# A change to a kernel

A Trainium2 kernel in raw Bass. Each change is traced through the code before it is run; then its result is given, and at the end why.

## The inputs

From the reference program:

~~~python
kernel_name = 'mk_gnn_preln_d2_gnn_r16_6fbc54'
~~~

The reference program's inputs, by name, type and shape:

~~~text
x: float32 [6250, 64]
src: int32 [200000]
dst: int32 [200000]
edge_attr_16: float32 [200000, 16]
L0_gnn_Wl1: float32 [64, 64]
L0_gnn_Wr1: float32 [64, 64]
L0_gnn_a1: float32 [4, 16]
L0_gnn_b1: float32 [64]
L0_gnn_Wl2: float32 [64, 64]
L0_gnn_Wr2: float32 [64, 64]
L0_gnn_a2: float32 [4, 16]
L0_gnn_b2: float32 [64]
L0_gnn_Wl3: float32 [64, 64]
L0_gnn_Wr3: float32 [64, 64]
L0_gnn_a3: float32 [4, 16]
L0_gnn_b3: float32 [64]
L1_gnn_W_edge: float32 [64, 16]
L1_gnn_b_edge: float32 [64]
L1_gnn_W1: float32 [64, 64]
L1_gnn_b1: float32 [64]
L1_gnn_gamma: float32 [64]
L1_gnn_beta: float32 [64]
L1_gnn_W2: float32 [64, 64]
L1_gnn_b2: float32 [64]
~~~

## The kernel

This version passes the check below. Parts that the changes do not touch are left out, as marked.

~~~python
from contextlib import ExitStack
import numpy as np
import concourse.bass as bass
from concourse import mybir
ALU = mybir.AluOpType
ACT = mybir.ActivationFunctionType
AX = mybir.AxisListType
F32 = mybir.dt.float32
BF16 = mybir.dt.bfloat16
F32R = mybir.dt.float32r
I16 = mybir.dt.int16
I32 = mybir.dt.int32
P = 128
N, C, H, O = 6250, 64, 4, 16
E, KE = 200000, 16
LAYERS = 3
G = 16
J = 1568
TURNS = J // G
# ... lines 20 to 29 stand in the diff
GB = 7
GROUPS = B // GB
EC = tuple(n * P for n in FETCHED)
HOT = tuple(GB * n for n in EC)
ECX, HOTX = max(EC), max(HOT)
PARTS = 2
# ... lines 36 to 41 left out
V = H * HO
TW = C + H
# ... lines 44 to 52 left out
def build(nc, t):
    with ExitStack() as ctx:
        def sb(name, shape, dt=F32):
            return ctx.enter_context(nc.sbuf_tensor("sb_" + name, shape, dt))
        def sem(name):
            return ctx.enter_context(nc.semaphore(name))
        def two(name):
            return [sem(f"{name}{k}") for k in range(2)]
        xl_table = nc.dram_tensor("xl_table", (NB, TW), F32, kind="Internal").ap()
        xr_table = nc.dram_tensor("xr_table", (NB, C), F32, kind="Internal").ap()
        marks = nc.dram_tensor("marks", (EP + NB, C), F32, kind="Internal").ap()
# ... lines 64 to 71 stand in the diff
        x = sb("x", [P, B, C])
# ... lines 73 to 90 left out
        XL = hot_f[1][:, 0:B * TW].rearrange("p (b r) -> p b r", b=B)
# ... lines 92 to 96 left out
        at = PARTS * B * TW
        staged, staged_code = [], []
# ... lines 99 to 103 left out
        left = wide[:, at:at + GB * TW]
        at += GB * TW
        attr = wide[:, at:at + 4 * P].rearrange("p (k e) -> p k e", k=2)
        assert at + 4 * P <= 2 * NB + 256
# ... lines 108 to 114 stand in the diff
        wa = sb("wa", [C, LAYERS, C])
# ... lines 116 to 150 left out
        xl = sb("xl", [P, 2, G, TW])
        mark = sb("mark", [P, 2, G, C])
# ... lines 153 to 158 left out
        lr = sb("lr", [P, G, C])
# ... lines 160 to 162 left out
        v_in = sb("v_in", [P, V, G1])
# ... lines 164 to 177 stand in the diff
        v_denom = v_turn[:, C:V, :]
        v_lin = v_in[:, 0:C, :]
# ... lines 180 to 182 left out
        pG = ctx.enter_context(nc.psum_tensor("pG", [P, MOST, 512], F32))
        pT, pP = pG[:, 0:2, :], pG[:, 2:4, :]
        pB = ctx.enter_context(nc.psum_tensor("pB", [P, 1536], F32))
        xr = pB[:, 0:C * G].rearrange("p (c g) -> p c g", g=G)
        at = C * G
# ... lines 188 to 197 left out
        at = V
# ... lines 199 to 228 left out
        s_code, s_hot, s_wide = two("code_in"), two("one_hot_built"), two("one_hot_widened")
        s_hot_out, s_hot_in = two("one_hot_stored"), two("one_hot_in")
        s_pg, s_sel, s_rows = two("pe_gathered"), two("rows_selected"), two("rows_copied")
        s_parts = sem("xl_parts_ready")
        s_part_steps, s_pick, s_mask = sem("dve_part_steps"), sem("dve_pick_steps"), sem("pick_masks_ready")
        s_idx, s_mark, s_xl = two("idx_in"), two("mark_in"), two("xl_gathered")
        s_passed = sem("waits_passed")
        s_xr_carried, s_xr_begun = sem("xr_carried"), sem("xr_begun")
        s_same, s_xrin, s_xr, s_added = sem("same_spread"), sem("xr_row_turned"), sem("xr_scanned"), sem("s_added")
# ... lines 238 to 260 left out
        def chain(eng, signal, base=0):
# ... lines 262 to 265 left out
            def last():
# ... lines 267 to 272 stand in the diff
            sp.dma_start(dst_i, t["dst_edges"]).then_inc(s_dst, 16)
# ... lines 274 to 280 left out
            sp.dma_start(lane_no[:, :], t["lane_no"].partition_broadcast(P)).then_inc(s_const, 16)
            sp.dma_start(w_gat[:, :, 0:C], t["w_left"]).then_inc(s_weights, 16)
            sp.dma_start(w_gat[:, :, TW:WW], t["w_right"]).then_inc(s_weights, 16)
            sp.dma_start(a_all[:, :], t["a_rows"].partition_broadcast(P)).then_inc(s_weights, 16)
            sp.dma_start(pe_src, t["src_pe_places"]).then_inc(s_src, 16)
            sp.dma_start(pe_src_r, t["src_pe_edges"]).then_inc(s_src, 16)
            sp.wait_ge(s_zero, 1)
            zeros = node_rows.rearrange("p b c -> p (b c)")
            with sp.Fori(0, J * C // (B * C)) as i:
                sp.dma_start(marks_runs[:, bass.ds(i * (B * C), B * C)], zeros[:, 0:B * C]).then_inc(s_filled, 16)
            sp.dma_start(b_all[:, :], t["b_rows"].partition_broadcast(P)).then_inc(s_late, 16)
# ... lines 292 to 294 left out
            sp.dma_start(be_all[:, :], t["b_edge"].partition_broadcast(P)).then_inc(s_late, 16)
            sp.dma_start(b2_all[:, :], t["b2"].partition_broadcast(P)).then_inc(s_late, 16)
# ... lines 297 to 300 left out
            for part in range(3):
# ... lines 302 to 310 stand in the diff
                sp.dma_start(idx[:, k, :], t["src_edges"][:, k * G:(k + 1) * G]).then_inc(s_idx[k], 16)
            def load_mark(turn, k):
                sp.dma_start(mark[:, k].rearrange("p g c -> p (g c)"),
# ... lines 314 to 328 stand in the diff
                sp.dma_start(state_runs[:, bass.ds(turn * (G * ROW), G * ROW)],
                             turn_out[:, k].rearrange("p g r -> p (g r)")).then_inc(s_stored[k], 16)
# ... lines 331 to 358 stand in the diff
                    sp.dma_start(mark[:, k].rearrange("p g c -> p (g c)"),
                                 marks_runs[:, k * (G * C):(k + 1) * (G * C)]).then_inc(s_mark[k], 16)
            tables_out(0)
            for k in range(2):
                sp.wait_ge(s_hot[k], 1)
# ... lines 364 to 412 stand in the diff
                sp.dma_start(xl_table.rearrange("(p b) c -> p b c", p=P)[:, sl, :], XL[:, sl, :]).then_inc(s_tab_l, 16)
            for k in range(2):
# ... lines 415 to 424 stand in the diff
            for g in range(GROUPS):
# ... lines 426 to 430 left out
        def _(pool):
# ... lines 432 to 443 left out
            def turn_gathers(use, k, blocks):
                pool.wait_ge(s_used[k], use)
                pool.wait_ge(s_idx[k], (use + 1) * 16)
                pool.sem_inc(s_passed, 1)
                for j in blocks:
                    gather(xl[:, k, j, :], xl_table, idx[:, k, j:j + 1]).then_inc(s_xl[k], 16)
            with pool.Fori(0, LAYERS) as l:
# ... lines 451 to 455 left out
                pool.wait_ge(s_tab_r, (l + 1) * (16 * GROUPS))
# ... lines 457 to 463 stand in the diff
                pool.wait_ge(s_stored[1], (l + 1) * (16 * PAIRS))
# ... lines 465 to 479 left out
        def share(k, q):
            lo, hi = SHARES[k][q]
# ... lines 482 to 487 left out
        def _(pe):
# ... lines 489 to 494 left out
            def pe_gather(copied, q, k, n=TW):
                pe.wait_ge(s_rows[q], copied)
                pe.sem_inc(s_passed, 1)
                if q and n == TW:
                    pe.wait_ge(s_pg[0], copied + 1)
                    pe.sem_inc(s_passed, 1)
                lo, hi, bank = share(k, q)
                for a in range(lo, hi):
                    for m in range(GB):
                        for part in range(PARTS):
                            rows = xl_part[part][:, m * GB * TW:(m + 1) * GB * TW].rearrange("p (b c) -> p b c", b=GB)
                            product = pe.matmul(pG[:, bank + a - lo, 0:GB * n], hot[k][:, m, a * P:(a + 1) * P], rows[:, :, 0:n],
                                                start=(m == 0 and part == 0), stop=(m == GB - 1 and part == PARTS - 1))
                product.then_inc(s_pg[q], 1)
# ... lines 509 to 516 left out
            def attention_layer(l, first):
# ... lines 518 to 533 left out
                if first:
                    pe.wait_ge(s_rank, 1)
                    pe.matmul(pB[:, 512:513], next_lane[:, :], ranks_f[:, 0, B - 1:B], start=True, stop=True).then_inc(s_rank, 1)
                    pe.wait_ge(s_fix_map, 1)
# ... lines 538 to 549 stand in the diff
                pe.transpose(pT[0:V, 0, P:2 * P], fin_m[:].rearrange("p o h -> p (o h)"), ident[:, :]).then_inc(s_finT, 1)
# ... lines 551 to 561 left out
            pe.wait_ge(s_parts, (LAYERS + 1) * GROUPS)
# ... lines 563 to 571 stand in the diff
                    for q in range(2):
                        for half in range(2):
                            rows = slice(half * 64, half * 64 + 64)
# ... lines 575 to 583 stand in the diff
# ... lines 584 to 612 left out
        def _(act):
            def copy(out, in_):
                return act.activation(out, in_, ACT.Copy)
# ... lines 616 to 622 left out
# ... lines 623 to 633 stand in the diff
                act.wait_ge(s_xr, scanned)
                copy(same_c[:, :, 1:G], same[:, bass.ds(turn, 1), 2:G1].to_broadcast([P, C, G - 1])).then_inc(s_same, 1)
            def spread_neg(turn):
# ... lines 637 to 643 stand in the diff
                act.wait_ge(s_pg[q], used)
                act.sem_inc(s_passed, 1)
                lo, hi, bank = share(k, q)
                copy(hot[k][:, :, lo * P:hi * P], staged[k][:, :, lo * P:hi * P]).then_inc(s_wide[q], 1)
            def widen_both(ready, filled, used, k, n=TW):
# ... lines 649 to 665 stand in the diff
            def hand_out_first(first_done, k):
                act.wait_ge(s_first_sums, first_done)
                copy(turn_out[:, k, :, 0:SUMS[2]], s_run[:, 0:SUMS[2], 1:G1].rearrange("p v g -> p g v"))
            def hand_out(all_done, k, lo=0):
                act.wait_ge(s_sums, all_done)
                copy(turn_out[:, k, :, lo:V], s_run[:, lo:V, 1:G1].rearrange("p v g -> p g v")).then_inc(s_out, 1)
            def hand_out_linear(all_done, stored, turn, k):
                act.wait_ge(s_sums, all_done)
                act.wait_ge(s_stored[k], stored)
                rows = turn_out[:, k].rearrange("p g r -> p (g r)")[:, 0:G * C]
                copy(rows.rearrange("p (g c) -> p g c", g=G), lin_run[:, :, 1:G1].rearrange("p c g -> p g c")).then_inc(s_out, 1)
                act.wait_ge(s_out, all_done)
                act.dma_start(agg_runs[:, bass.ds(turn * (G * C), G * C)], rows).then_inc(s_stored[k], 16)
# ... lines 679 to 682 left out
            def sums_carry():
                copy(v_in[:, :, 0:1], s_run[:, :, G:G1])
            def attention_turn(l, i, k, fresh=False, ahead=3):
# ... lines 686 to 691 stand in the diff
                    copy(xr_carry[:, :].unsqueeze(2), xr[:, :, G - 1:G]).then_inc(s_xr_carried, 1)
# ... lines 693 to 700 left out
                else:
                    act.wait_ge(s_xr_carried, l * (TURNS - 1) + turn + 1)
                    act.sem_inc(s_passed, 1)
# ... lines 704 to 718 stand in the diff
                else:
                    sums_carry()
                    hand_out_max(use * 16, k)
# ... lines 722 to 724 left out
            def attention_layer(l, fresh):
                for g in range(GROUPS):
                    act.wait_ge(s_hT, l * GROUPS + (g + 1))
                    copy(hT[:, 0:4, :], pT[0:C, 0, :].rearrange("p (i q) -> p i q", i=4))
                    copy(hT[:, 4:GB, :], pT[0:C, 1, 0:3 * P].rearrange("p (i q) -> p i q", i=3)).then_inc(s_hTc, 1)
                    act.wait_ge(s_pp, l * GROUPS + (g + 1))
                    for lo, both in ((0, pG[:, 2, 0:3 * WW]), (3, pG[:, 3, 0:3 * WW]), (6, pB[:, 0:WW])):
                        both = both.rearrange("p (i q) -> p i q", q=WW)
                        n = both.shape[1]
                        copy(XL[:, g * GB + lo:g * GB + lo + n, :], both[:, :, 0:TW])
                        ins = copy(XR[:, g * GB + lo:g * GB + lo + n, :], both[:, :, TW:WW])
                    ins.then_inc(s_xlxr, 1)
# ... lines 737 to 767 stand in the diff
                    for k in range(2):
                        attention_turn(l, i, k, fresh=fresh)
                for ahead in (3, 2, 1, 0):
# ... lines 771 to 779 left out
            def low_part(g):
                act.wait_ge(s_left, g + 1)
                copy(xl_part[1][:, g * GB * TW:(g + 1) * GB * TW], left).then_inc(s_parts, 1)
            for g in range(GROUPS):
# ... lines 784 to 791 left out
                copy(xl_part[0][:, g * GB * TW:(g + 1) * GB * TW], XL[:, sl, :].rearrange("p b c -> p (b c)")).then_inc(s_high, 1)
            low_part(GROUPS - 1)
            def relu_rows(turn, turn_all):
                act.wait_ge(s_sums, turn_all)
                copy(same_part.rearrange("p (c g) -> p c g", g=G1), same[:, bass.ds(turn, 1), :].to_broadcast([P, LIN_SUMS[1], G1]))
                copy(v_lin[:, :, 0:1], lin_run[:, :, G:G1]).then_inc(s_same, 1)
                act.wait_ge(s_lin, turn + 1)
                act.activation(v_lin[:, :, 1:G1], s[:].rearrange("p g c -> p c g"), ACT.Relu).then_inc(s_lin_relu, 1)
            def linear_turn(i, k, first=False, last=False):
# ... lines 801 to 821 stand in the diff
# ... lines 822 to 833 left out
            for g in range(GROUPS):
                act.wait_ge(s_zT, g + 1)
                copy(zT[:, g * GB * P:(g * GB + 4) * P], pT[0:C, 0, :])
                copy(zT[:, (g * GB + 4) * P:(g + 1) * GB * P], pT[0:C, 1, 0:3 * P]).then_inc(s_zTc, 1)
# ... lines 838 to 852 left out
        def _(dve):
# ... lines 854 to 979 left out
            def build_one_hot(built, k):
                dve.wait_ge(s_code[k], (built + 1) * 16)
                dve.sem_inc(s_passed, 1)
                ts(staged[k].rearrange("p m e -> p (m e)"), staged_code[k], code_no[:, 0:1], None, ALU.is_equal).then_inc(s_hot[k], 1)
            def select_stage(k, q, stage, width=TW):
                lo, hi, bank = share(k, q)
                n = (3, 2, 1)[stage] * width
                at = (4, 2, 1)[stage] * width
                rows = pG[:, bank:bank + hi - lo, :]
                return dve.copy_predicated(rows[:, :, 0:n], over(pick_turn[:, k, stage, lo:hi], n), rows[:, :, at:at + n])
            def select_rows(gathered, masked, selects, k, q, width=TW):
                dve.wait_ge(s_mask, masked)
                dve.sem_inc(s_passed, 1)
                dve.wait_ge(s_pg[q], gathered)
                dve.sem_inc(s_passed, 1)
                select_stage(k, q, 0, width).then_inc(s_pick, 1)
                dve.wait_ge(s_pick, selects * 2 + 1)
                dve.sem_inc(s_passed, 1)
                select_stage(k, q, 1, width).then_inc(s_pick, 1)
                dve.wait_ge(s_pick, selects * 2 + 2)
                dve.sem_inc(s_passed, 1)
                select_stage(k, q, 2, width).then_inc(s_sel[q], 1)
            def cut_parts(g, base):
                done, last, steps = chain(dve, s_part_steps, base + g * 2)
                src = XL[:, g * GB:(g + 1) * GB, :].rearrange("p b c -> p (b c)")
# ... lines 1005 to 1008 left out
            def begin_xr(turn_all, turn, k, carried):
                dve.wait_ge(s_xrin, turn_all + 1)
# ... lines 1011 to 1022 left out
            def linear_sums(turn_all):
                dve.wait_ge(s_out, turn_all)
                for lo, hi in zip(LIN_SUMS[:-2], LIN_SUMS[1:-1]):
                    scan_sums(same_part, lo, hi)
                scan_sums(same_part, LIN_SUMS[-2], LIN_SUMS[-1]).then_inc(s_sums, 1)
            def attention_turn(l, i, k, last=False, build=False):
# ... lines 1029 to 1039 stand in the diff
                e_turn = e_in[:, 0, :, 1:G1]
                done(red(e_turn.rearrange("p h g -> p g h"), lr[:].rearrange("p g (h o) -> p g h o", h=H), AX.X, ALU.add)); steps_done()
                done(tt(e_turn, e_turn, xl[:, k, :, C:TW].rearrange("p g h -> p h g"), ALU.add)); steps_done()
# ... lines 1043 to 1049 left out
                if last:
# ... lines 1051 to 1053 left out
                    dve.wait_ge(s_used[k], use + 1)
# ... lines 1055 to 1058 left out
                    scan_sums(f_flat, SUMS[1], SUMS[2]).then_inc(s_first_sums, 1)
# ... lines 1060 to 1069 stand in the diff
                    dve.wait_ge(s_v, turn_all)
                    tt(v_g[:].rearrange("p g (h o) -> p g h o", h=H), xl_heads, weights, ALU.mult).then_inc(s_used[k], 1)
                    dve.wait_ge(s_pick, picks + 1)
                    dve.sem_inc(s_passed, 1)
                    select_stage(1 - k, 0, 1).then_inc(s_pick, 1)
                    begin_xr(turn_all + 1, bass.ds(turn + 1, 1), 1 - k, l * (TURNS - 1) + turn + 1)
                    dve.wait_ge(s_pick, picks + 2)
# ... lines 1077 to 1085 stand in the diff
                    dve.wait_ge(s_v, turn_all + 1)
                    dve.wait_ge(s_out, turn_all)
                    scan_sums(f_flat, SUMS[0], SUMS[1])
                    dve.wait_ge(s_pick, picks + 3)
# ... lines 1090 to 1092 left out
                    dve.wait_ge(s_pick, picks + 4)
# ... lines 1094 to 1098 left out
            def attention_layer(l, build, nodes=True):
                for g in range(GROUPS):
                    dve.wait_ge(s_xlxr, l * GROUPS + (g + 1))
                    cut_parts(g, l * (2 * GROUPS))
# ... lines 1103 to 1110 stand in the diff
                dve.sem_inc(s_passed, 1)
# ... lines 1112 to 1118 stand in the diff
                attention_turn(l, PAIRS - 2, 0, build=build)
# ... lines 1120 to 1131 left out
            def fix_group(l, g, n=V):
# ... lines 1133 to 1137 left out
                dve.copy_predicated(node_rows[:, sl, 0:n], over(fix_mask[:, sl].bitcast(I32), n), pF[:, :, 0:n]).then_inc(s_fixed, 1)
# ... lines 1139 to 1168 left out
            def node_groups(l):
                cp(row_p, b_all[:, bass.ds(l * C, C)])
                done, last, steps = chain(dve, s_node, l * K_NODE)
                for g in range(GROUPS):
# ... lines 1173 to 1180 left out
                    ts(h[:, sl, :], h[:, sl, :], floor_all[:, bass.ds(l, 1)], None, ALU.max).then_inc(s_h, 1)
# ... lines 1182 to 1193 left out
            def left_part(g):
                dve.wait_ge(s_high, g + 1)
                dve.wait_ge(s_parts, LAYERS * GROUPS + g)
                src = XL[:, g * GB:(g + 1) * GB, :].rearrange("p b c -> p (b c)")
                tt(left, src, xl_part[0][:, g * GB * TW:(g + 1) * GB * TW].bitcast(F32), ALU.subtract).then_inc(s_left, 1)
# ... lines 1199 to 1226 left out
            left_part(GROUPS - 1)
# ... lines 1228 to 1243 stand in the diff
                dve.sem_inc(s_used[k], 1)
# ... lines 1245 to 1306 left out
def kernel(**inputs):
# ... lines 1308 to 1313 left out
    src = np.zeros(EP, np.int32)
# ... lines 1315 to 1318 left out
    dst[-1] = N + 1
# ... lines 1320 to 1325 stand in the diff
        "dst_edges": dst[1:1 + EP].reshape(P, J),
        "dst_before": dst[0:EP].reshape(P, J),
        "dst_next_run": dst[1 + J::J].reshape(P, 1),
# ... lines 1329 to 1337 left out
# ... lines 1338 to 1345 stand in the diff
        "run_no": (np.arange(P, dtype=np.float32) * J).reshape(P, 1),
        "lane_no": np.arange(P, dtype=np.float32),
# ... lines 1348 to 1354 left out
~~~

## The check

Each version is built for the chip and then run in the instruction-level simulator with its race detector on. The run must end, and the outputs must be finite and agree with the reference within bounds. A version can fail by a data race, a semaphore race, a deadlock, NaN or inf, wrong values, a read of memory that it has not written, or a refusal by the build. The simulator fills memory that was never written with NaN and refuses most reads of bytes that still belong to an earlier tile. The race detector takes semaphore waits and drains, with what follows from them, as order. Queue order serves between TensorE's matmuls and transposes, except in the row-tile case below; on another engine it does not order a compute instruction's write after an earlier compute instruction's read, whatever the distance. It also counts as data races, when nothing orders them, two engines on one PSUM bank and 32-partition quadrant, reads included; two matmuls from different row tiles of one tiling mode into one bank and quadrant; and two Pool instructions in which different Q7 cores both read or both write the same 16 partitions, the cores being counted from each operand's start partition. A wait on an engine's compute instruction covers its earlier compute instructions. Most reads of SBUF or PSUM bytes last written under another tensor's name are refused, padding included.

## Change 1, to the kernel above

~~~diff
--- before.py
+++ after.py
@@ -20,10 +20,13 @@
 PAIRS = TURNS // 2
 FETCHED = (4, 5)
 PAIR = sum(FETCHED)
+STEPS = TURNS + 2
+STEP_PAIRS = PAIRS + 1
 MOST = max(FETCHED)
 SHARES = tuple(((0, n - 2), (n - 2, n)) for n in FETCHED)
 SHARE_BANK = (0, MOST - 2)
 GD = tuple(G - n for n in FETCHED)
+AHEAD_AT = tuple(GD[0] - PAIR + k * FETCHED[0] for k in range(2))
 EP = P * J
 B = 49
 NB = P * B
@@ -64,8 +67,8 @@
         state_rows = nc.dram_tensor("state_rows", (EP + 1, ROW), F32, kind="Internal").ap()
         agg_rows = nc.dram_tensor("agg_rows", (EP + 1, C), F32, kind="Internal").ap()
         splitters = nc.dram_tensor("splitters", (SROWS,), I32, kind="Internal").ap()
-        codes = nc.dram_tensor("codes", (TURNS, HOTX), I16, kind="Internal").ap()
-        hots = nc.dram_tensor("hots", (TURNS, P, HOTX), BF16, kind="Internal").ap()
+        codes = nc.dram_tensor("codes", (STEPS, HOTX), I16, kind="Internal").ap()
+        hots = nc.dram_tensor("hots", (STEPS, P, HOTX), BF16, kind="Internal").ap()
         marks_runs = marks[0:EP, :].rearrange("(p j) c -> p (j c)", p=P)
         state_runs = state_rows[0:EP, :].rearrange("(p j) c -> p (j c)", p=P)
         agg_runs = agg_rows[0:EP, :].rearrange("(p j) c -> p (j c)", p=P)
@@ -108,7 +111,7 @@
         ident = sb("ident", [P, P])
         node_no = sb("node_no", [P, B])
         code_no = sb("code_no", [P, 1])
-        pick = sb("pick", [P, 3, PAIRS * PAIR])
+        pick = sb("pick", [P, 3, STEP_PAIRS * PAIR])
         pick_turn = sb("pick_turn", [P, 2, 3, MOST], I32)
         run_no = sb("run_no", [P, 1])
         w_gat = sb("w_gat", [C, LAYERS, WW])
@@ -164,14 +167,14 @@
         v_g = sb("v_g", [P, G, C])
         s_run = sb("s_run", [P, V, G1])
         turn_out = sb("turn_out", [P, 2, G, ROW])
-        pe_src = s[0:TURNS].rearrange("p g c -> p (g c)")[:, 0:ECX].bitcast(I32)
-        pe_tmp = lr[0:TURNS].rearrange("p g c -> p (g c)")[:, 0:ECX]
+        pe_src = s[0:STEPS].rearrange("p g c -> p (g c)")[:, 0:ECX].bitcast(I32)
+        pe_tmp = lr[0:STEPS].rearrange("p g c -> p (g c)")[:, 0:ECX]
         out_flat = turn_out[:].rearrange("p k g r -> p (k g r)")
-        src_r = out_flat[:, 0:3 * PAIRS * PAIR].rearrange("p (a n) -> p a n", a=3)
-        pe_codes = [xl[0:TURNS, 1].rearrange("p g c -> p (g c)")[:, 0:3 * ECX // 2].bitcast(I16),
-                    v_g[0:TURNS].rearrange("p g c -> p (g c)")[:, 0:3 * ECX // 2].bitcast(I16),
-                    out_flat[0:TURNS, 3 * PAIRS * PAIR + 1:3 * PAIRS * PAIR + 1 + ECX // 2].bitcast(I16)]
-        pe_src_r = v_in[:].rearrange("p v g -> p (v g)")[:, 0:PAIRS * PAIR].bitcast(I32)
+        src_r = out_flat[:, 0:3 * STEP_PAIRS * PAIR].rearrange("p (a n) -> p a n", a=3)
+        pe_codes = [xl[0:STEPS, 1].rearrange("p g c -> p (g c)")[:, 0:3 * ECX // 2].bitcast(I16),
+                    v_g[0:STEPS].rearrange("p g c -> p (g c)")[:, 0:3 * ECX // 2].bitcast(I16),
+                    out_flat[0:STEPS, 3 * STEP_PAIRS * PAIR:3 * STEP_PAIRS * PAIR + ECX // 2].bitcast(I16)]
+        pe_src_r = v_in[:].rearrange("p v g -> p (v g)")[:, 0:STEP_PAIRS * PAIR].bitcast(I32)
         src_r_flat = src_r[:, 0, :]
         v_turn = v_in[:, :, 1:G1]
         v_heads = v_turn[:, 0:C, :].rearrange("p (o h) g -> p g h o", h=H)
@@ -267,6 +270,9 @@
                 eng.wait_ge(signal, base + count[0])
             return done, last, count
         K_TURN, K_ENDS, K_NODE = 5, 10, 4 * GROUPS
+        LAYER_ROWS = tuple(16 * (PAIRS * GD[k] - (PAIR, 0)[k]) for k in range(2))
+        def rows_of(l, before, k):
+            return l * LAYER_ROWS[k] + before * (16 * GD[k]) + 16 * (AHEAD_AT[0], GD[1])[k]
         block = ctx.enter_context(nc.Block())
         @block.sync
         def _(sp):
@@ -302,9 +308,9 @@
                 sp.dma_start(codes[:, 3 * part * ECX:min(3 * part + 3, GB) * ECX], pe_codes[part]).then_inc(s_code_out, 16)
             sp.wait_ge(s_code_out, 48)
             sp.wait_ge(s_index, 1)
-            def code_row(turn, k):
+            def code_row(step, k):
                 sp.dma_start(staged_code[k].rearrange("p (m e) -> p m e", m=GB),
-                             codes[bass.ds(turn, 1), :].rearrange("a (m e) -> (a m) e", m=GB)[:, ECX - EC[k]:ECX].partition_broadcast(P)
+                             codes[bass.ds(step, 1), :].rearrange("a (m e) -> (a m) e", m=GB)[:, ECX - EC[k]:ECX].partition_broadcast(P)
                              ).then_inc(s_code[k], 16)
             for k in range(2):
                 code_row(k, k)
@@ -314,15 +320,15 @@
                              marks_runs[:, bass.ds(turn * (G * C), G * C)]).then_inc(s_mark[k], 16)
             def load_attr(turn, k):
                 sp.dma_start(attr[:, k, :], t["attr_t"][bass.ds(turn, 1)].rearrange("a p q -> (a p) q")).then_inc(s_attr[k], 16)
-            def next_idx(gathered, turn, k):
-                sp.wait_ge(s_xl[k], gathered * (16 * GD[k]))
+            def next_idx(l, before, turn, k):
+                sp.wait_ge(s_xl[k], rows_of(l, before, k))
                 sp.sem_inc(s_passed, 1)
                 load_idx(turn, k)
             def load_idx(turn, k):
                 sp.dma_start(idx[:, k, :], t["src_edges"][:, bass.ds(turn * G, G)]).then_inc(s_idx[k], 16)
-            def load_hot(turn, k):
+            def load_hot(step, k):
                 sp.dma_start(staged[k].rearrange("p m e -> p (m e)"),
-                             hots[bass.ds(turn, 1)].rearrange("a p e -> (a p) e")[:, 0:HOT[k]]).then_inc(s_hot_in[k], 16)
+                             hots[bass.ds(step, 1)].rearrange("a p e -> (a p) e")[:, 0:HOT[k]]).then_inc(s_hot_in[k], 16)
             def store_turn(turn_all, turn, k):
                 sp.wait_ge(s_out, turn_all + 1)
                 sp.sem_inc(s_passed, 1)
@@ -331,28 +337,29 @@
             def next_mark(turn_all, ahead, k):
                 sp.wait_ge(s_xr, turn_all + 1)
                 load_mark(ahead, k)
-            def next_hot(turn_all, ahead, k):
-                sp.wait_ge(s_wide[1], turn_all + 2)
+            def next_hot(widened, ahead, k):
+                sp.wait_ge(s_wide[1], widened)
                 sp.sem_inc(s_passed, 1)
                 load_hot(ahead, k)
-            def fresh_hot(built, turn, k):
+            def fresh_hot(built, step, k):
                 sp.wait_ge(s_hot[k], built)
                 sp.sem_inc(s_passed, 1)
-                store_hot(turn, k)
-            def store_hot(turn, k):
-                sp.dma_start(hots[bass.ds(turn, 1)].rearrange("a p e -> (a p) e")[:, 0:HOT[k]], staged[k].rearrange("p m e -> p (m e)")).then_inc(s_hot_out[k], 16)
-            def load_code(stored, widened, turn, k):
+                store_hot(step, k)
+            def store_hot(step, k):
+                sp.dma_start(hots[bass.ds(step, 1)].rearrange("a p e -> (a p) e")[:, 0:HOT[k]], staged[k].rearrange("p m e -> p (m e)")).then_inc(s_hot_out[k], 16)
+            def load_code(stored, widened, step, k):
                 sp.wait_ge(s_hot_out[k], stored * 16)
                 sp.sem_inc(s_passed, 1)
                 sp.wait_ge(s_wide[1], widened)
                 sp.sem_inc(s_passed, 1)
-                code_row(turn, k)
+                code_row(step, k)
             def tables_out(l):
                 for g in range(GROUPS):
                     sl = slice(g * GB, (g + 1) * GB)
                     sp.wait_ge(s_xlxr, l * GROUPS + (g + 1))
                     sp.dma_start(xl_table.rearrange("(p b) c -> p b c", p=P)[:, sl, :], XL[:, sl, :]).then_inc(s_tab_l, 16)
                     sp.dma_start(xr_table.rearrange("(p b) c -> p b c", p=P)[:, sl, :], XR[:, sl, :]).then_inc(s_tab_r, 16)
+            def first_marks(l):
                 sp.wait_ge(s_marked, (l + 1) * (16 * B))
                 sp.sem_inc(s_passed, 1)
                 for k in range(2):
@@ -364,49 +371,56 @@
                 store_hot(k, k)
             for k in range(2):
                 load_code(1, 1 + k, 2 + k, k)
-            fresh_hot(2, 2, 0)
-            next_idx(1, 2, 0)
+            for k in range(2):
+                fresh_hot(2, 2 + k, k)
+                load_code(2, 3 + k, 4 + k, k)
+            fresh_hot(3, 4, 0)
+            first_marks(0)
+            next_idx(0, 0, 2, 0)
             with sp.Fori(0, PAIRS - 3) as i:
                 for k in range(2):
                     next_mark(2 * i + k, 2 * i + (2 + k), k)
-                    fresh_hot(i + (k + 2), 2 * i + (3 + k), 1 - k)
-                    load_code(i + 2, 2 * i + (3 + k), 2 * i + (4 + k), k)
-                    next_idx(i + (1 + k), 2 * i + (3 + k), 1 - k)
+                    fresh_hot(i + (k + 3), 2 * i + (5 + k), 1 - k)
+                    load_code(i + 3, 2 * i + (5 + k), 2 * i + (6 + k), k)
+                    next_idx(0, i + k, 2 * i + (3 + k), 1 - k)
                     store_turn(2 * i + k, 2 * i + k, k)
             for turn in range(TURNS - 6, TURNS):
                 if turn + 2 < TURNS:
                     next_mark(turn, turn + 2, turn % 2)
                 if turn + 3 < TURNS:
-                    fresh_hot((turn + 3) // 2 + 1, turn + 3, (turn + 3) % 2)
+                    fresh_hot((turn + 5) // 2 + 1, turn + 5, (turn + 5) % 2)
                 if turn + 4 < TURNS:
-                    load_code((turn + 4) // 2, turn + 3, turn + 4, turn % 2)
+                    load_code((turn + 6) // 2, turn + 5, turn + 6, turn % 2)
                 if turn + 1 < TURNS:
-                    next_idx((turn + 1) // 2 + 1, (turn + 3) % TURNS, (turn + 1) % 2)
+                    next_idx(0, (turn + 1) // 2, (turn + 3) % TURNS, (turn + 1) % 2)
                 store_turn(turn, turn, turn % 2)
             sp.wait_ge(s_local, 16)
             for k in range(2):
-                sp.wait_ge(s_hot_out[k], 16 * PAIRS)
-                sp.wait_ge(s_wide[1], TURNS - 1 + k)
+                sp.wait_ge(s_hot_out[k], 16 * STEP_PAIRS)
+                sp.wait_ge(s_wide[1], STEPS - 1 + k)
                 load_hot(k, k)
             with sp.Fori(1, LAYERS) as l:
                 tables_out(l)
-                sp.wait_ge(s_wide[1], l * TURNS + 1)
-                sp.sem_inc(s_passed, 1)
-                load_hot(2, 0)
-                next_idx(l * PAIRS + 1, 2, 0)
+                for step in range(2, 5):
+                    next_hot(l * STEPS + (step - 1), step, step % 2)
+                first_marks(l)
+                next_idx(l, 0, 2, 0)
                 with sp.Fori(0, PAIRS - 2) as i:
                     for k in range(2):
                         next_mark(l * TURNS + 2 * i + k, 2 * i + (2 + k), k)
-                        next_hot(l * TURNS + 2 * i + k, 2 * i + (3 + k), 1 - k)
-                        next_idx(l * PAIRS + i + (1 + k), 2 * i + (3 + k), 1 - k)
+                        next_hot(l * STEPS + 2 * i + (k + 4), 2 * i + (5 + k), 1 - k)
+                        next_idx(l, i + k, 2 * i + (3 + k), 1 - k)
                         store_turn(l * TURNS + 2 * i + k, 2 * i + k, k)
                 for turn in range(TURNS - 4, TURNS):
                     if turn + 2 < TURNS:
                         next_mark(l * TURNS + turn, turn + 2, turn % 2)
                     if turn + 1 < TURNS:
-                        next_hot(l * TURNS + turn, (turn + 3) % TURNS, (turn + 1) % 2)
-                        next_idx(l * PAIRS + ((turn + 1) // 2 + 1), (turn + 3) % TURNS, (turn + 1) % 2)
+                        if turn + 3 < TURNS:
+                            next_hot(l * STEPS + (turn + 4), turn + 5, (turn + 1) % 2)
+                        next_idx(l, (turn + 1) // 2, (turn + 3) % TURNS, (turn + 1) % 2)
                     store_turn(l * TURNS + turn, turn, turn % 2)
+                for k in range(2):
+                    next_hot(l * STEPS + (STEPS - 1 + k), l * 2 + (k - 2), k)
             for g in range(GROUPS):
                 sl = slice(g * GB, (g + 1) * GB)
                 sp.wait_ge(s_gin, g + 1)
@@ -415,10 +429,10 @@
                 sp.dma_start(attr[:, k, :], t["attr_t"][k]).then_inc(s_attr[k], 16)
             with sp.Fori(0, PAIRS - 1) as i:
                 for k in range(2):
-                    sp.wait_ge(s_xl[k], (i + (LAYERS * PAIRS + 1)) * (16 * GD[k]))
+                    sp.wait_ge(s_xl[k], (i + 1) * (16 * GD[k]) + LAYERS * LAYER_ROWS[k])
                     load_idx(2 * i + (2 + k), k)
-                    sp.wait_ge(s_wide[1], 2 * i + (LAYERS * TURNS + k + 1))
-                    load_hot(2 * i + (2 + k), k)
+                    sp.wait_ge(s_wide[1], 2 * i + (LAYERS * STEPS + k + 1))
+                    load_hot(2 * i + (4 + k), k)
                     sp.wait_ge(s_ea[k], i + 1)
                     load_attr(2 * i + (2 + k), k)
             result = t["out"].rearrange("(p b) c -> p b c", p=P)
@@ -457,7 +471,9 @@
                 pool.wait_ge(s_tab_l, (l + 1) * (16 * GROUPS))
                 pool.sem_inc(s_passed, 1)
                 gather(xr_first[:, :], xr_table, run_first[:, 0:1]).then_inc(s_xr_first, 16)
-                with pool.Fori(0, PAIRS) as i:
+                turn_gathers(l * PAIRS, 0, range(AHEAD_AT[0]))
+                turn_gathers(l * PAIRS, 1, range(GD[1]))
+                with pool.Fori(1, PAIRS) as i:
                     for k in range(2):
                         turn_gathers(l * PAIRS + i, k, range(GD[k]))
                 pool.wait_ge(s_stored[0], (l + 1) * (16 * PAIRS))
@@ -538,12 +554,12 @@
                     pe.matmul(pB[:, 576:576 + B], fix_part[:, :], fix_block[:, :], start=True, stop=True).then_inc(s_fix_map, 1)
                 pe.wait_ge(s_parts, (l + 1) * GROUPS)
                 pe.sem_inc(s_passed, 1)
-                with pe.Fori(0, PAIRS) as i:
+                with pe.Fori(0, STEP_PAIRS) as i:
                     for k in range(2):
                         for q in range(2):
-                            pe.wait_ge(s_wide[q], l * TURNS + 2 * i + (k + 1))
+                            pe.wait_ge(s_wide[q], l * STEPS + 2 * i + (k + 1))
                             pe.sem_inc(s_passed, 1)
-                            pe_gather(l * TURNS + 2 * i + k, q, k)
+                            pe_gather(l * STEPS + 2 * i + k, q, k)
                 pe.wait_ge(s_fin, l + 1)
                 pe.sem_inc(s_passed, 1)
                 pe.transpose(pT[0:V, 0, 0:P], fin_s[:, :], ident[:, :])
@@ -563,9 +579,9 @@
             pe.sem_inc(s_passed, 1)
             with pe.Fori(0, PAIRS) as i:
                 for k in range(2):
-                    pe.wait_ge(s_wide[0], 2 * i + (LAYERS * TURNS + k + 1))
+                    pe.wait_ge(s_wide[0], 2 * i + (LAYERS * STEPS + k + 1))
                     pe.sem_inc(s_passed, 1)
-                    pe_gather(2 * i + (LAYERS * TURNS + k), 0, k, C)
+                    pe_gather(2 * i + (LAYERS * STEPS + k), 0, k, C)
                     pe.wait_ge(s_attr[k], (i + 1) * 16)
                     pe.wait_ge(s_ea_used, 2 * i + k)
                     pe.sem_inc(s_passed, 1)
@@ -575,9 +591,9 @@
                             product = pe.matmul(pE[:, half * 512 + q * 256:half * 512 + q * 256 + 256], attr[rows, k, q * P:(q + 1) * P],
                                                 w_blk[rows, half * 256:half * 256 + 256], start=True, stop=True)
                     product.then_inc(s_ea[k], 1)
-                    pe.wait_ge(s_wide[1], 2 * i + (LAYERS * TURNS + k + 1))
+                    pe.wait_ge(s_wide[1], 2 * i + (LAYERS * STEPS + k + 1))
                     pe.sem_inc(s_passed, 1)
-                    pe_gather(2 * i + (LAYERS * TURNS + k), 1, k, C)
+                    pe_gather(2 * i + (LAYERS * STEPS + k), 1, k, C)
             pe.wait_ge(s_fin, LAYERS + 1)
             pe.transpose(pT[0:C, 0, 0:P], fin_s[:, 0:C], ident[:, :]).then_inc(s_finT, 1)
             pe.wait_ge(s_rsc, LAYERS + 1)
@@ -623,11 +639,12 @@
             act.dma_start(split_all, splitters.partition_broadcast(P)).then_inc(s_split_in, 16)
             act.wait_ge(s_std, 1)
             act.activation(stat[:, 2, :], stat[:, 1, :], ACT.Sqrt).then_inc(s_std, 1)
-            def rows_copied(selected, used, q, k, n=TW):
+            def rows_copied(selected, used, q, k, n=TW, ahead=False):
                 act.wait_ge(s_sel[q], selected)
                 act.wait_ge(s_used[k], used)
                 lo, hi, bank = share(k, q)
-                copy(xl[:, k, GD[k] + lo:GD[k] + hi, 0:n], pG[:, bank:bank + hi - lo, 0:n]).then_inc(s_rows[q], 1)
+                buf, at = (0, AHEAD_AT[k]) if ahead else (k, GD[k])
+                copy(xl[:, buf, at + lo:at + hi, 0:n], pG[:, bank:bank + hi - lo, 0:n]).then_inc(s_rows[q], 1)
             def turn_masks(i, k):
                 copy(pick_turn[:, k, :, 0:FETCHED[k]], pick[:, :, bass.ds(i * PAIR + k * FETCHED[0], FETCHED[k])]).then_inc(s_mask, 1)
             def spread_same(scanned, turn):
@@ -637,7 +654,7 @@
                 act.activation(neg_h[:, :, :], same[:, bass.ds(turn, 1), :].to_broadcast([P, H, G1]), ACT.Identity, bias=neg_col[:, 0:1], scale=-NEG).then_inc(s_e_carried, 1)
             def turn_marks(marked, k):
                 act.wait_ge(s_mark[k], marked)
-                copy(xr[:, :, 1:G], mark[:, k, 1:G, :].rearrange("p g c -> p c g")).then_inc(s_xrin, 1)
+                copy(xr[:, :, 1:G].rearrange("p c g -> p g c"), mark[:, k, 1:G, :]).then_inc(s_xrin, 1)
             def widen(ready, filled, used, k, q, n=TW):
                 act.wait_ge(ready[k], filled)
                 act.sem_inc(s_passed, 1)
@@ -649,17 +666,17 @@
                 for q in range(2):
                     widen(ready, filled, used, k, q, n)
             def widen_first(l, i, k, fresh):
-                used = l * TURNS + 2 * i + (k + 2)
+                used = l * STEPS + 2 * i + (k + 4)
                 if fresh:
-                    widen(s_hot, i + (k + 2), used, 1 - k, 0)
+                    widen(s_hot, i + (k + 3), used, 1 - k, 0)
                 else:
-                    widen(s_hot_in, (l * PAIRS + i) * 16 - (PAIRS - 2 - k) * 16, used, 1 - k, 0)
+                    widen(s_hot_in, (l * STEP_PAIRS + i) * 16 - (STEP_PAIRS - 3 - k) * 16, used, 1 - k, 0)
             def widen_second(l, i, k, fresh):
-                used = l * TURNS + 2 * i + (k + 1)
+                used = l * STEPS + 2 * i + (k + 3)
                 if fresh:
-                    widen(s_hot, i + 2, used, k, 1)
+                    widen(s_hot, i + 3, used, k, 1)
                 else:
-                    widen(s_hot_in, (l * PAIRS + i) * 16 - (PAIRS - 2) * 16, used, k, 1)
+                    widen(s_hot_in, (l * STEP_PAIRS + i) * 16 - (STEP_PAIRS - 3) * 16, used, k, 1)
             def hand_out_max(stored, k):
                 act.wait_ge(s_stored[k], stored)
                 copy(turn_out[:, k, :, V:ROW], m_run[:, k, :, 1:G1].rearrange("p h g -> p g h"))
@@ -686,6 +703,7 @@
                 use = l * PAIRS + i
                 turn = 2 * i + k
                 turn_all = l * TURNS + 2 * i + k
+                selected = l * STEPS + 2 * i + (k + 4)
                 last = ahead == 0
                 if not last:
                     act.wait_ge(s_added, turn_all + 1)
@@ -704,15 +722,15 @@
                     turn_marks((use + k + 1) * 16, 1 - k)
                     act.wait_ge(s_used[k], use + 1)
                     sums_factors().then_inc(s_f, 1)
-                    rows_copied(turn_all + 2, use + k, 0, 1 - k)
+                    rows_copied(selected, use + k, 0, 1 - k)
                     copy(v_turn[:, 0:C, :].rearrange("p c g -> p g c"), v_g[:].rearrange("p g (h o) -> p g o h", h=H)).then_inc(s_v, 1)
                     copy(e_in[:, 0, :, 0:1], m_run[:, k, :, G:G1])
                     spread_neg(turn + 1)
                     if ahead >= 2:
                         widen_second(l, i, k, fresh)
                         spread_same(turn_all + 2, turn + 2)
-                        turn_masks(i + 1, k)
-                    rows_copied(turn_all + 2, use + k, 1, 1 - k)
+                        turn_masks(i + 2, k)
+                    rows_copied(selected, use + k, 1, 1 - k)
                 act.wait_ge(s_sums, turn_all + 1)
                 if last:
                     hand_out(turn_all + 1, k, SUMS[2])
@@ -737,31 +755,35 @@
                 act.wait_ge(s_masks, 1)
                 spread_same(l * TURNS, 0)
                 spread_neg(0)
-                turn_masks(0, 0)
+                for k in range(2):
+                    turn_masks(0, k)
+                def widen_step(step, q):
+                    if fresh:
+                        widen(s_hot, step // 2 + 1, max(step - 1, 0), step % 2, q)
+                    else:
+                        widen(s_hot_in, (l - 1) * (STEP_PAIRS * 16) + (step // 2 + 1) * 16, l * STEPS + max(step - 1, 0), step % 2, q)
                 if fresh:
                     act.wait_ge(s_filled, 16 * (2 + J // B))
-                    widen_both(s_hot, 1, 0, 0)
-                else:
-                    widen_both(s_hot_in, (l - 1) * (PAIRS * 16) + 16, l * TURNS, 0)
+                for q in range(2):
+                    widen_step(0, q)
                 act.wait_ge(s_parts, (l + 1) * GROUPS)
                 act.sem_inc(s_passed, 1)
                 act.wait_ge(s_tab_l, (l + 1) * (16 * GROUPS))
                 act.sem_inc(s_passed, 1)
-                if fresh:
-                    widen_both(s_hot, 1, 0, 1)
-                else:
-                    widen_both(s_hot_in, (l - 1) * (PAIRS * 16) + 16, l * TURNS, 1)
                 for q in range(2):
-                    rows_copied(l * TURNS + 1, l * PAIRS, q, 0)
+                    widen_step(1, q)
+                for step in range(3):
+                    for q in range(2):
+                        rows_copied(l * STEPS + (step + 1), l * PAIRS, q, step % 2, ahead=step < 2)
+                    if step < 2:
+                        turn_masks(1, step)
+                        for q in range(2):
+                            widen_step(step + 2, q)
                 act.wait_ge(s_start, l + 1)
                 act.sem_inc(s_passed, 1)
                 turn_marks((l * PAIRS + 1) * 16, 0)
                 spread_same(l * TURNS + 1, 1)
-                turn_masks(0, 1)
-                if fresh:
-                    widen(s_hot, 2, 1, 0, 0)
-                else:
-                    widen(s_hot_in, (l - 1) * (PAIRS * 16) + 32, l * TURNS + 1, 0, 0)
+                widen_step(4, 0)
                 if fresh:
                     act.activation(rf[0:1, 0:1], stat[0:1, 0, 0:1], ACT.Exp)
                 with act.Fori(0, PAIRS - 2) as i:
@@ -801,21 +823,22 @@
                 use = i + LAYERS * PAIRS
                 turn = 2 * i + k
                 turn_all = 2 * i + (k + LAYERS * TURNS)
+                step_all = 2 * i + (k + LAYERS * STEPS)
                 if not first:
                     relu_rows(turn - 1, turn_all - 1)
                     if not last:
-                        widen_both(s_hot_in, (i + k) * 16 + ((LAYERS - 1) * PAIRS + 1) * 16, turn_all, 1 - k, C)
-                rows_copied(turn_all + 1, use, 0, k, C)
+                        widen_both(s_hot_in, (i + k) * 16 + ((LAYERS - 1) * STEP_PAIRS + 1) * 16, step_all, 1 - k, C)
+                rows_copied(step_all + 1, use, 0, k, C)
                 if not last:
-                    turn_masks(i + k, 1 - k)
+                    turn_masks(i + (k + 1), 1 - k)
                 if not first:
                     hand_out_linear(turn_all, (use + k - 1) * 16, turn - 1, 1 - k)
-                rows_copied(turn_all + 1, use, 1, k, C)
-            turn_masks(0, 0)
-            widen_both(s_hot_in, (LAYERS - 1) * (PAIRS * 16) + 16, LAYERS * TURNS, 0, C)
+                rows_copied(step_all + 1, use, 1, k, C)
+            turn_masks(1, 0)
+            widen_both(s_hot_in, (LAYERS - 1) * (STEP_PAIRS * 16) + 16, LAYERS * STEPS, 0, C)
             act.wait_ge(s_parts, (LAYERS + 1) * GROUPS)
             act.wait_ge(s_tab_l, 16 * GROUPS * (LAYERS + 1))
-            widen_both(s_hot_in, (LAYERS - 1) * (PAIRS * 16) + 16, LAYERS * TURNS, 1, C)
+            widen_both(s_hot_in, (LAYERS - 1) * (STEP_PAIRS * 16) + 16, LAYERS * STEPS, 1, C)
             linear_turn(0, 0, first=True)
             linear_turn(0, 1)
             with act.Fori(1, PAIRS - 1) as i:
@@ -1029,11 +1052,12 @@
                 use = l * PAIRS + i
                 turn = 2 * i + k
                 turn_all = l * TURNS + 2 * i + k
+                step_all = l * STEPS + 2 * i + (k + 2)
                 done, steps_done, steps = chain(dve, s_turn, turn_all * K_TURN)
                 dve.wait_ge(s_xr, turn_all + 1)
                 for q in range(2):
-                    dve.wait_ge(s_rows[q], turn_all + 1)
-                dve.wait_ge(s_xl[k], (use + 1) * (16 * GD[k]))
+                    dve.wait_ge(s_rows[q], step_all + 1)
+                dve.wait_ge(s_xl[k], rows_of(l, i, k))
                 tt(s[:], xl[:, k, :, 0:C], xr.rearrange("p c g -> p g c"), ALU.add).then_inc(s_added, 1)
                 dve.wait_ge(s_added, turn_all + 1)
                 done(dve.scalar_tensor_tensor(out=lr[:], in0=s[:], scalar=0.0, in1=blocks(a_turn, G), op0=ALU.max, op1=ALU.mult)); steps_done()
@@ -1060,10 +1084,10 @@
                     scan_sums(f_flat, SUMS[2], SUMS[3])
                     scan_sums(f_flat, SUMS[3], SUMS[4]).then_inc(s_sums, 1)
                 else:
-                    picks = (turn_all + 1) * 4
-                    dve.wait_ge(s_mask, turn_all + 2)
+                    picks = (step_all + 1) * 4
+                    dve.wait_ge(s_mask, step_all + 2)
                     dve.sem_inc(s_passed, 1)
-                    dve.wait_ge(s_pg[0], turn_all + 2)
+                    dve.wait_ge(s_pg[0], step_all + 2)
                     dve.sem_inc(s_passed, 1)
                     select_stage(1 - k, 0, 0).then_inc(s_pick, 1)
                     dve.wait_ge(s_w, turn_all + 1)
@@ -1077,9 +1101,9 @@
                     dve.sem_inc(s_passed, 1)
                     select_stage(1 - k, 0, 2).then_inc(s_sel[0], 1)
                     if build:
-                        build_one_hot(i + (1 + k), 1 - k)
+                        build_one_hot(i + (2 + k), 1 - k)
                     scan_xr(turn_all + 1)
-                    dve.wait_ge(s_pg[1], turn_all + 2)
+                    dve.wait_ge(s_pg[1], step_all + 2)
                     dve.sem_inc(s_passed, 1)
                     select_stage(1 - k, 1, 0).then_inc(s_pick, 1)
                     dve.wait_ge(s_f, turn_all + 1)
@@ -1103,8 +1127,11 @@
                 ts(a_turn, a_all[:, bass.ds(l * C, C)], 1.0 - SLOPE, None, ALU.mult)
                 dve.memset(e_in[:, 0, :, 0:1], NEG)
                 dve.memset(v_in[:, :, 0:1], 0.0)
-                for q in range(2):
-                    select_rows(l * TURNS + 1, l * TURNS + 1, l * (2 * TURNS) + q, 0, q)
+                for step in range(3):
+                    for q in range(2):
+                        select_rows(l * STEPS + (step + 1), l * STEPS + (step + 1), l * (2 * STEPS) + (2 * step + q), step % 2, q)
+                    if build and step < 2:
+                        build_one_hot(1, step)
                 dve.wait_ge(s_xr_first, (l + 1) * 16)
                 cp(xr_carry[:, :], xr_first[:, :]).then_inc(s_start, 1)
                 dve.wait_ge(s_start, l + 1)
@@ -1112,7 +1139,7 @@
                 begin_xr(l * TURNS, slice(0, 1), 0, None)
                 scan_xr(l * TURNS)
                 if build:
-                    build_one_hot(1, 0)
+                    build_one_hot(2, 0)
                 with dve.Fori(0, PAIRS - 2) as i:
                     for k in range(2):
                         attention_turn(l, i, k, build=build)
@@ -1228,16 +1255,17 @@
             def linear_turn(i, k, first=False):
                 turn = 2 * i + k
                 turn_all = 2 * i + (k + LAYERS * TURNS)
-                selects = 4 * i + (2 * k + 2 * LAYERS * TURNS)
+                step_all = 2 * i + (k + LAYERS * STEPS)
+                selects = 4 * i + (2 * k + 2 * LAYERS * STEPS)
                 if not first:
                     dve.wait_ge(s_lin_relu, turn)
                     dve.wait_ge(s_same, turn_all)
                     linear_sums(2 * i + (LAYERS * TURNS + k - 1))
-                select_rows(turn_all + 1, turn_all + 1, selects, k, 0, C)
-                select_rows(turn_all + 1, turn_all + 1, selects + 1, k, 1, C)
-                dve.wait_ge(s_rows[0], turn_all + 1)
-                dve.wait_ge(s_rows[1], turn_all + 1)
-                dve.wait_ge(s_xl[k], (i + (LAYERS * PAIRS + 1)) * (16 * GD[k]))
+                select_rows(step_all + 1, step_all + 1, selects, k, 0, C)
+                select_rows(step_all + 1, step_all + 1, selects + 1, k, 1, C)
+                dve.wait_ge(s_rows[0], step_all + 1)
+                dve.wait_ge(s_rows[1], step_all + 1)
+                dve.wait_ge(s_xl[k], (i + 1) * (16 * GD[k]) + LAYERS * LAYER_ROWS[k])
                 dve.wait_ge(s_ea[k], i + 1)
                 tt(s[:], xl[:, k, :, 0:C], pE.rearrange("p (g c) -> p g c", g=G), ALU.add).then_inc(s_lin, 1)
                 dve.wait_ge(s_lin, turn + 1)
@@ -1320,6 +1348,9 @@
     attr = np.zeros((EP, KE), np.float32)
     attr[:E] = arr["edge_attr_16"]
     attr_t = attr.reshape(P, TURNS, 2, 2, 4, KE).transpose(1, 2, 4, 5, 3, 0).reshape(TURNS, P, 2 * P)
+    by_turn = src.reshape(P, TURNS, G)
+    ahead = [by_turn[:, 0:1, AHEAD_AT[k] + FETCHED[k] - MOST:AHEAD_AT[k] + FETCHED[k]] for k in range(2)]
+    by_step = np.concatenate(ahead + [by_turn[:, :, G - MOST:]], axis=1)
     data = {
         "x_nodes": x_nodes,
         "src_edges": src.reshape(P, J),
@@ -1338,8 +1369,8 @@
         "channel_cols": np.stack([arr["L1_gnn_b1"], arr["L1_gnn_gamma"], arr["L1_gnn_beta"]], axis=1),
         "b_edge": arr["L1_gnn_b_edge"],
         "b2": arr["L1_gnn_b2"],
-        "src_pe_places": src.reshape(P, TURNS, G)[:, :, G - MOST:].transpose(1, 2, 0).reshape(TURNS, ECX),
-        "src_pe_edges": np.concatenate([src.reshape(P, TURNS, G)[:, k::2, GD[k]:] for k in range(2)], axis=2).reshape(P, PAIRS * PAIR),
+        "src_pe_places": by_step.transpose(1, 2, 0).reshape(STEPS, ECX),
+        "src_pe_edges": np.concatenate([by_step[:, k::2, MOST - FETCHED[k]:] for k in range(2)], axis=2).reshape(P, STEP_PAIRS * PAIR),
         "code_no": (np.arange(P, dtype=np.float32) * GB).reshape(P, 1),
         "identity": np.eye(P, dtype=np.float32),
         "node_no": np.arange(NB, dtype=np.float32).reshape(P, B),
~~~

### Trace

1. Hunks in order.
- Constants: STEPS = 100, STEP_PAIRS = 50, AHEAD_AT = (3, 7).
- `codes`, `hots`, `pick`, `pe_src`, `pe_tmp`, `pe_codes`, `src_r`, `pe_src_r`: sized by steps.
- `LAYER_ROWS`, `rows_of`: thresholds for `s_xl`.
- SP helpers: `next_idx`, `next_hot`, `load_code` take new counts; the mark loads leave `tables_out` for `first_marks`.
- SP prologue, layer-0 loop, later layers and linear loop: re-indexed, with two more steps of hots and codes in the prologue.
- Pool: turn 0 gathers 3 rows and turn 1 its 11 before the loop; the remaining turns start at i = 1.
- PE: 50 step pairs per layer, on `s_wide` and `s_pg`.
- ACT: `rows_copied(ahead=)`, rearranged `turn_marks`, re-indexed `widen_*`, new prologue `widen_step`, `turn_masks`, linear counts.
- DVE: `step_all`, three select steps and two builds in the prologue, `build_one_hot(2, 0)`, linear counts.
- Host: `by_step`.

2. Row coverage of turn 0. Step 0 copies 4 rows to `xl[:, 0, 3:7]`, step 1 copies 5 to 7:12, step 2 (`at = GD[0]` = 12) copies 4 to 12:16, and Pool gathers slots 0..2. All 16 are covered once. On the host, `ahead[0]` takes 2:7, whose last four are 3..6, and `ahead[1]` takes 7:12. Both match.

3. `s_xl` counts. For k=0, layer 0 adds 3 + 48*12 = 579 gathers, and LAYER_ROWS[0] = 16*(49*12 - 9) = 16*579. `rows_of(0, 0, 0)` = 48, i.e. 3 gathers; `rows_of(0, 48, 0)` = 16*579. For k=1 the first value is 16*11. The linear wait, 3*LAYER_ROWS + (i+1)*16*GD, fits the full gathers there. This closes.

4. Scratch views. `src_r` takes 3*450 = 1350 words and the third code view starts at word 1350 and ends at 1670. These do not overlap. `pe_src_r` takes 450 words of `v_in`, below the 64*17 already covered by `v_lin`. `pick` grows by 108 bytes per partition. 100 partitions is legal.

5. Layer-0 prologue, ACT against PE. `widen_step(0, q)` waits `s_hot[0]` >= 1 and `s_pg` >= 0; `widen_step(1, q)` waits `s_hot[1]` >= 1. PE makes step 0's products, giving `s_pg` = 1. DVE needs `s_mask` >= 1, which the two `turn_masks(0, k)` meet. DVE selects step 0, giving `s_sel` = 1, and ACT's `rows_copied(1, 0, q, 0, ahead=True)` follows. Then ACT runs `turn_masks(1, 0)` and `widen_step(2, q)`, which waits `s_hot[0]` >= 2 and `s_pg[q]` >= 1.

6. Does `s_hot[0]` reach 2? DVE, after step 0's selects, runs `build_one_hot(1, 0)`, waiting `s_code[0]` >= 32. SP supplies it by `load_code(1, 1, 2, 0)`: `s_hot_out[0]` >= 16 and `s_wide[1]` >= 1. Both are met by step 0. The same holds for k=1: `load_code(1, 2, 3, 1)` wants `s_wide[1]` >= 2, which step 1 gives. So `s_hot` = (2, 2) and ACT widens steps 2 and 3.

7. SP continues: `fresh_hot(2, 2, 0)` passes at `s_hot[0]` = 2 and `load_code(2, 3, 4, 0)` passes once `s_wide[1]` = 3. `fresh_hot(2, 3, 1)` passes at `s_hot[1]` = 2, and `load_code(2, 4, 5, 1)` passes at `s_wide[1]` = 4, the second half of step 3. Nothing blocks here. The next SP lines are `fresh_hot(3, 4, 0)` and then `first_marks(0)`.

8. Who brings `s_hot[0]` to 3, and what must happen before it? `fresh_hot` begins with `sp.wait_ge(s_hot[k], built)`, so SP waits for `s_hot[0]` >= 3. The builds with k=0 are the initial one (to 1), `build_one_hot(1, 0)` (to 2), and `build_one_hot(2, 0)` (to 3). In DVE's program the third stands after `begin_xr(l * TURNS, slice(0, 1), 0, None)` and `scan_xr(l * TURNS)`.

9. `begin_xr` opens with `dve.wait_ge(s_xrin, turn_all + 1)`, here >= 1. The increment is in ACT's `turn_marks`: `.then_inc(s_xrin, 1)`, after `act.wait_ge(s_mark[k], marked)`. ACT reaches `turn_marks((l * PAIRS + 1) * 16, 0)` after `s_start` >= 1, so it wants `s_mark[0]` >= 16.

10. Could something else raise `s_mark[0]`? The loads are `load_mark`, called by `next_mark`, and the mark DMA now in `first_marks`. `next_mark(2 * i + k, ...)` comes later on SP and itself waits `s_xr` >= 1. The count is 1 first load plus 48 next loads = 49 per parity and layer, exactly the `l * PAIRS` in the wait, so a hidden extra load would break the passing count. The first mark load is therefore behind SP's wait of step 8.

11. The loop is closed: SP at `s_hot[0]` >= 3 holds back `first_marks(0)`; ACT at `s_mark[0]` >= 16 holds back `s_xrin`; DVE at `s_xrin` >= 1 holds back `build_one_hot(2, 0)`. Could the code load free it? `code_row(4, 0)` has already been issued in step 7, but DVE is not at the build. Could ACT bypass the mark wait? Its stream is sequential and `widen_step(4, 0)` is also behind it. In the old program `tables_out(0)` issued the marks before `fresh_hot(2, 2, 0)`, so the same DVE order did not close a loop.

12. Later layers. There `first_marks(l)` follows `next_hot(l * STEPS + (step - 1), ...)` for steps 2, 3 and 4. The last wants `s_wide[1]` >= 100*l + 3, given by `widen_step(2, 1)` ahead of `turn_marks`. No loop there, but layer 0 never ends.

13. Earlier race candidates. Step 1's ahead copy writes buffer 0 while waiting on `s_used[1]`; the previous copy on ACT has already waited `s_used[0]` >= `l * PAIRS`, so buffer 0 is free. Hot buffer reuse at step 2 waits `s_pg[q]` >= 1, and PSUM reuse at PE's next step waits `s_rows[q]` >= copied. The rearranged `turn_marks` copy still pairs (g, c) on both sides. None of these fails before the loop.

14. Forecast: the deeper hot prologue moved the first mark loads behind a third one-hot that DVE builds only after consuming those marks. The cycle SP, ACT, DVE is met in layer 0 on every schedule. No earlier race was found in the printed lines. A deadlock is expected.

Verdict before the run: it deadlocks (chance of passing: 3 in 100).

### Result

The version deadlocked.

~~~text
DeadlockException: Deadlock detected!
simulate(): machine quiescent with 8 timeline(s) still parked — deadlock:
  Core 0: ACT waits for SP, SP waits for DVE, DVE waits for ACT.
  The program has branches, so an instruction said to be still to come may never run.
  Core 0: ACT is stuck at I-2834 (Activation, kernel.py:631): mark_in0 (Sem161) is 0 and must be >= 16. SP I-160 (DMACopy, kernel.py:366) would add 16, but comes 3 instructions after I-156, where SP is stuck; 6 more instructions would add to it.
  Core 0: SP is stuck at I-156 (EventSemaphore, just before kernel.py:349): one_hot_built0 (Sem141) is 2 and must be >= 3. DVE I-4472 (TensorScalarPtr, kernel.py:1006) would add 1, but comes 4 instructions after I-4466, where DVE is stuck; 1 more instruction would add to it.
  Core 0: DVE is stuck at I-4466 (TensorScalarPtr, kernel.py:1036): xr_row_turned (Sem169) is 0 and must be >= 1. ACT I-2834 (Activation, kernel.py:631) would add 1, but ACT is stuck at it; 11 more instructions would add to it.
  Core 0: PE is stuck at I-1750 (EventSemaphore, just before kernel.py:522): one_hot_widened0 (Sem143) is 4 and must be >= 5. ACT I-2841 (Activation, kernel.py:631) would add 1, but comes 4 instructions after I-2834, where ACT is stuck; 17 more instructions would add to it.
  Core 0: PL is stuck at I-6872 (FusedRegOps, just before kernel.py:447): xl_used0 (Sem172) is 0 and must be >= 1. DVE I-4527 (TensorTensor, kernel.py:1095) would add 1, but comes 2
~~~

## Trying a fix

Steps 8 to 11 found this fault: SP holds at one_hot_built0 = 2 of 3, ACT at mark_in0 = 0 of 16, DVE at xr_row_turned = 0 of 1. One repair is to issue `first_marks(0)` before SP's wait in `fresh_hot(3, 4, 0)`; swapping them keeps the deeper hot prologue.

~~~diff
--- before.py
+++ after.py
@@ -375,6 +375,6 @@
                 fresh_hot(2, 2 + k, k)
                 load_code(2, 3 + k, 4 + k, k)
+            first_marks(0)
             fresh_hot(3, 4, 0)
-            first_marks(0)
             next_idx(0, 0, 2, 0)
             with sp.Fori(0, PAIRS - 3) as i:
~~~

With the marks issued first, ACT raises `s_xrin`, DVE scans and builds step 4 from the code row already loaded, and `s_hot[0]` reaches 3. The new order puts the `s_marked` wait earlier; the old program waited for it earlier still, so Pool likely needs nothing from the later SP lines. Counts for hots, codes, masks and picks close over 100 steps per layer. The main risk is a fault hidden behind layer 0's prologue or in left-out lines. Chance of passing: 85 in 100.

The patched version passed the check.

The pass confirms that moving the first mark loads ahead of the third-build wait ends the cycle, though the patched version was not run on a chip. It cures the fault and keeps the three-step prologue. Storing step 4's one-hot now also waits for `s_marked`. That Pool needs nothing later from SP was a guess at left-out lines, and the pass bears it out. By the printed lines, building step 4 before `begin_xr` on DVE would also break the cycle.

## Why change 1 failed

The rule comes from the code: each engine's stream stops at its unmet wait, so a load must not stand behind a wait whose increment needs that load's data. Before the change, `tables_out(0)` issued the first marks ahead of every `fresh_hot`. The Trainium skill's page on debugging hangs lists unsatisfiable semaphore waits as a cause of kernel hangs, so a chip would hang too (not run).

The trace in hindsight. The forecast was right, and steps 8 to 11 decided it. Step 10 leaned partly on the passing count to exclude an unprinted mark load; the message settles that, since it places the next increment of the mark semaphore in SP's instructions still to come. PE's stop also fits step 11, since `widen_step(4, 0)` stands behind the mark wait. The patched version's pass supports steps 2, 3 and 13, whose lines the repair leaves alone.

To carry over. When a load is moved later on one engine's queue, list the waits now ahead of it. Follow each to its incrementing instruction, and check that this instruction stands neither behind a consumer of the moved load nor, through any chain of waits on other engines, behind a wait that only such a consumer meets.
